# A change to a kernel

A Trainium2 kernel in raw Bass. Each change is traced through the code before it is run; then its result is given, and at the end why.

## The inputs

From the reference program:

~~~python
kernel_name = 'mk_gnn_resnorm_d4_gnn_r8_927f0b'
~~~

The reference program's inputs, by name, type and shape:

~~~text
x: float32 [12500, 64]
src: int32 [200000]
dst: int32 [200000]
edge_attr_64: float32 [200000, 64]
L0_gnn_W: float32 [64, 256]
L0_gnn_att_src: float32 [4, 64]
L0_gnn_att_dst: float32 [4, 64]
L0_gnn_bias: float32 [256]
L0_gnn_Wl: float32 [256, 64]
L0_gnn_bl: float32 [64]
L2_gnn_We_w: float32 [64, 64]
L2_gnn_We_b: float32 [64]
L2_gnn_eps: float32 [1, 1]
L2_gnn_W1: float32 [64, 128]
L2_gnn_b1: float32 [128]
L2_gnn_W2: float32 [128, 64]
L2_gnn_b2: float32 [64]
L3_gnn_Wl1: float32 [128, 64]
L3_gnn_bl1: float32 [128]
L3_gnn_Wr1: float32 [128, 64]
L3_gnn_Wl2: float32 [32, 128]
L3_gnn_bl2: float32 [32]
L3_gnn_Wr2: float32 [32, 128]
L3_gnn_Wl3: float32 [128, 32]
L3_gnn_bl3: float32 [128]
L3_gnn_Wr3: float32 [128, 32]
L3_gnn_Wl4: float32 [64, 128]
L3_gnn_bl4: float32 [64]
L3_gnn_Wr4: float32 [64, 128]
~~~

## The kernel

This version passes the check below. Parts that the changes do not touch are left out, as marked.

~~~python
import math
from contextlib import ExitStack
import concourse.bass as bass
from concourse import mybir
F32 = mybir.dt.float32
BF16 = mybir.dt.bfloat16
I32 = mybir.dt.int32
ALU = mybir.AluOpType
ACT = mybir.ActivationFunctionType
X_AXIS = mybir.AxisListType.X
P = 128
N_NODES = 12500
N_EDGES = 200000
D = 64
H = 4
HID = 128
LAT = 32
TILES = -(-N_NODES // P)
TAIL = N_NODES - (TILES - 1) * P
NPAD = TILES * P
C = 4
GE = P * C
SLOTS = 8
ROUNDS = -(-N_EDGES // (GE * SLOTS))
GROUPS = ROUNDS * SLOTS
FULL_GROUPS = N_EDGES // GE
EDGE_TAIL_P = (N_EDGES - FULL_GROUPS * GE) // C
TB = 7
BLOCKS = TILES // TB
HALF = TB * P // 2
NEG_SLOPE = 0.2
LN_EPS = 1e-5
GATW = H * D + H + 1
GAT_ROW = D + H
SLOTS_AT = TILES * 3 * D
assert BLOCKS * TB == TILES and SLOTS % 4 == 0 and SLOTS & (SLOTS - 1) == 0 and (N_EDGES - FULL_GROUPS * GE) % C == 0
class Chain:
    def __init__(self, eng, sem):
        self.eng, self.sem, self.base, self.it, self.per, self.n = eng, sem, 0, 0, 0, 0
    def loop(self, it, per):
        if self.per == 0:
            self.base += self.n
        self.it, self.per, self.n = it, per, 0
    def __call__(self, ins):
        self.n += 1
        ins.then_inc(self.sem, 1)
        self.eng.wait_ge(self.sem, (self.base + self.n) if self.per == 0 else self.it * self.per + (self.base + self.n))
    def close(self, trips):
        assert self.n == self.per, (self.n, self.per)
        self.base += trips * self.per
        self.it, self.per, self.n = 0, 0, 0
def build(nc, x, edge_attr, src_r, dst_r, dst_b, w, out):
    ctx = ExitStack()
    with ctx:
        def sb(name, shape, dt=F32):
            return ctx.enter_context(nc.sbuf_tensor(name, shape, dt))
        def sem(name):
            return ctx.enter_context(nc.semaphore(name))
        passes = [
            dict(name="gat", parts=1, n=GATW, row=GAT_ROW),
            dict(name="dev", parts=3, n=2 * D, row=6 * D),
            dict(name="gine", parts=1, n=2 * D, row=D),
            dict(name="sage1", parts=3, n=D, row=3 * D),
            dict(name="sage2", parts=3, n=LAT, row=3 * LAT),
# ... lines 65 to 67 left out
        for ps in passes:
            dt = F32 if ps["parts"] == 1 else BF16
            ps["dt"] = dt
            ps["table"] = nc.dram_tensor(f"table_{ps['name']}", (NPAD, ps["row"]), dt, kind="Internal").ap()
            ps["table_tiles"] = ps["table"].rearrange("(t p) w -> p t w", p=P)
            ps["table_done"] = sem(f"table_done_{ps['name']}")
            for key in ("first_hot", "first_agg", "first_acc", "rest_hot", "rest_agg", "rest_acc"):
                ps[key] = sem(f"{key}_{ps['name']}")
        STORING = ["gat", "gine", "sage1", "sage2", "sage3"]
        mlp, norm = ["gine", "sage1", "sage3"], ["gat", "dev", "gine", "sage4"]
        step_users = {"stack_ready": ["gat"] + mlp, "turned": ["gat"] + mlp, "copied": ["gat"] + mlp, "hidden": mlp,
                      "relued": mlp, "product": ["gat"] + mlp, "var_ready": norm, "std_ready": norm}
        step_sem = {key: sem(key) for key in step_users}
        def block_count(key, name, b):
            return b + (step_users[key].index(name) * BLOCKS + 1)
        gathered = [sem(f"gathered_{s}") for s in range(SLOTS)]
        idx_loaded = [sem(f"idx_loaded_{s}") for s in range(SLOTS)]
        slots_free = sem("slots_free")
        group_acc, rows_free, rows_cut = sem("group_acc"), sem("rows_free"), sem("rows_cut")
        dstb_free = sem("dstb_free")
        dstb_loaded = [sem(f"dstb_loaded_{s}") for s in range(2)]
        edges_loaded = [sem(f"edges_loaded_{s}") for s in range(SLOTS)]
        nodehot_ready, expand_done, expand_open = sem("nodehot_ready"), sem("expand_done"), sem("expand_open")
        logit_ready, weight_ready = sem("logit_ready"), sem("weight_ready")
        loaded, consts_ready, x_loaded = sem("loaded"), sem("consts_ready"), sem("x_loaded")
        prep_v, prep_t, span_in, span_red = sem("prep_v"), sem("prep_t"), sem("span_in"), sem("span_red")
        prep_done, score_t, score_c, score_m = sem("prep_done"), sem("score_t"), sem("score_c"), sem("score_m")
        range_in, range_red, self_in, self_exp = sem("range_in"), sem("range_red"), sem("self_in"), sem("self_exp")
        chain_sem, group_chain_sem = sem("vector_step"), sem("vector_group_step")
        out_done = sem("out_done")
        waits_passed = sem("waits_passed")
        score_mm, score_in, score_rows_free, group_numbers = sem("score_mm"), sem("score_in"), sem("score_rows_free"), sem("group_numbers")
        dev_in, dev_out = sem("dev_in"), sem("dev_out")
        pass_open = sem("pass_open")
        rows_ready = [None] + [sem(f"rows_ready_{k}") for k in range(1, len(passes) + 1)]
        X = sb("X", [P, TILES, D])
        ACC = sb("ACC", [P, TILES * GATW])
        DEG = sb("DEG", [P, TILES])
        RDEG = sb("RDEG", [P, TILES])
        DST = sb("DST", [P, (GROUPS + 1) * C])
        NODE = sb("NODE", [P, TILES])
        TBASE = sb("TBASE", [P, TILES])
        COL = sb("COL", [P, P])
        IDENT = sb("IDENT", [P, P])
        ZEROS = sb("ZEROS", [P, GATW], BF16)
        ZERO = ZEROS[:, 0:P]
        SPAN = sb("SPAN", [P, GROUPS + 1, 2], I32)
        SCHED = sb("SCHED", [P, BLOCKS + 2], I32)
# ... lines 116 to 123 left out
        msg = sb("msg", [P, 2, C, H * D])
        wparts = sb("wparts", [P, 2, C, 3, H + 1])
        lg = sb("lg", [P, 3, C, H])
        VALS = sb("VALS", [P, TILES, 3, 2 * H], BF16)
        ASRC = sb("ASRC", [P, TILES, 2 * H])
        WSELF = sb("WSELF", [P, TILES, H])
# ... lines 130 to 133 left out
        for k, ps in enumerate(passes):
# ... lines 135 to 144 left out
        score_rows = tmp_flat[:, 0:TB * GAT_ROW]
# ... lines 146 to 150 left out
        def early(rows, cols):
            at = used[0]
            used[0] += cols
            return ACC[0:rows, at:at + cols]
        W = early(D, H * D)
# ... lines 156 to 158 left out
        BD = early(P, 2 * P).rearrange("p (a k) -> p a k", a=2)
# ... lines 160 to 167 left out
        MST = sb("MST", [P, 2, D])
        CV = sb("CV", [P, D])
# ... lines 170 to 180 left out
        def psum(name, cols):
            return ctx.enter_context(nc.psum_tensor(name, [P, cols], F32))
# ... lines 183 to 188 left out
        ps_exp = ps_exp_all[:, 0:C * 2 * H].rearrange("p (c k) -> p c k", c=C)
        def flat(lo, n, cols):
            return ACC[:, lo * TILES:lo * TILES + TILES * cols].rearrange("p (t k) -> p t k", k=cols)
        acc_of = [flat(0, 0, ps["n"]) for ps in passes]
# ... lines 193 to 218 left out
        N_CONST = 16 * len(const_loads)
        N_X = 16
        block = ctx.enter_context(nc.Block())
        def upper_halves(ap):
            dims = ["a", "b", "c", "d"][:len(ap.shape) - 1]
            lead = " ".join(dims[:-1] + [""]) if len(dims) > 1 else ""
            last = dims[-1]
            axes = f"p {lead}"
            return ap.bitcast(BF16).rearrange(f"{axes}({last} two) -> {axes}{last} two", two=2)[(slice(None),) * len(ap.shape) + (1,)]
        def parts_of(n):
            return big[:, 0:n], big[:, TB * 2 * D:TB * 2 * D + n], tmp_flat[:, 2 * TB * D:2 * TB * D + n]
        def settle(eng):
            eng.sem_inc(waits_passed, 1)
        def load_span(eng, regs, g):
            eng.reg_load(regs, SPAN[0:1, bass.ds(g, 1), :].rearrange("p a b -> p (a b)"))
        def span(eng, regs):
            return (eng.snap(regs[0], min_val=0, max_val=TILES - 1), eng.snap(regs[1], min_val=1, max_val=TILES))
        def sweep(eng, one_round, finish, dense):
            with eng.Fori(0, BLOCKS) as b:
                r0 = eng.value_load(SCHED[0:1, bass.ds(b, 1)], min_val=0, max_val=ROUNDS)
                r1 = eng.value_load(SCHED[0:1, bass.ds(b + 1, 1)], min_val=0, max_val=ROUNDS)
                with eng.If(r0 < r1):
                    with eng.Fori(r0, r1) as r:
                        one_round(nc.s_assert_within(r, 0, ROUNDS - 1, skip_runtime_bounds_check_because="r < r1 <= ROUNDS"))
                last_block = eng.value_load(SCHED[0:1, BLOCKS + 1:BLOCKS + 2], min_val=0, max_val=BLOCKS)
                with eng.If(last_block.eq(b)):
                    finish()
                dense(b)
        @block.sync
        def _(sp):
            for dst, src in const_loads:
                sp.dma_start(dst, src).then_inc(loaded, 16)
            sp.dma_start(X[:, :, :], x.rearrange("(t p) d -> p t d", p=P)).then_inc(x_loaded, 16)
            def feed(k):
                ps = passes[k]
                def load_dst(s, g):
                    sp.wait_ge(dstb_free, g + 1)
                    sp.dma_start(dstb[:, s % 2, :], dst_b[bass.ds(g, 1), :].rearrange("a e -> (a e)").partition_broadcast(P)).then_inc(dstb_loaded[s % 2], 16)
                def one(i, s, edges):
                    g = i * SLOTS + s
                    sp.wait_ge(slots_free, g + (k * GROUPS + 1))
                    sp.dma_start(idx[:, s, :], src_r[:, bass.ds(g * C, C)]).then_inc(idx_loaded[s], 16)
                    if ps["name"] == "gat":
                        load_dst(s + 1, g + 1)
                    if ps["name"] == "gine":
                        if not edges:
                            sp.sem_inc(edges_loaded[s], 16)
                        else:
                            sp.dma_start(ps["buf"][0:edges, s, :, D:2 * D],
                                         edge_attr[bass.ds(g * GE, edges * C), :].rearrange("(p c) d -> p c d", c=C)).then_inc(edges_loaded[s], 16)
                if ps["name"] == "gat":
                    load_dst(0, 0)
                if ps["name"] != "gine":
                    with sp.Fori(0, ROUNDS) as i:
                        for s in range(SLOTS):
                            one(i, s, P)
                else:
                    with sp.Fori(0, ROUNDS - 1) as i:
                        for s in range(SLOTS):
                            one(i, s, P)
                    for s in range(SLOTS):
                        g = (ROUNDS - 1) * SLOTS + s
                        one(ROUNDS - 1, s, P if g < FULL_GROUPS else EDGE_TAIL_P if g == FULL_GROUPS else 0)
            with sp.Fori(0, BLOCKS) as b:
                sp.wait_ge(score_m, b + 1)
                sp.dma_start(passes[0]["table_tiles"][:, bass.ds(b * TB, TB), :],
                             score_rows.rearrange("p (t k) -> p t k", t=TB)).then_inc(passes[0]["table_done"], 16)
                sp.wait_ge(passes[0]["table_done"], b * 16 + 16)
                sp.sem_inc(score_rows_free, 1)
            for k in range(len(passes)):
                feed(k)
        @block.gpsimd
        def _(pool):
            pool.iota(COL[:, :], [[1, P]], base=0, channel_multiplier=0, allow_small_or_imprecise_dtypes=True).then_inc(consts_ready, 1)
            pool.iota(TBASE[:, :], [[P, TILES]], base=0, channel_multiplier=0, allow_small_or_imprecise_dtypes=True).then_inc(consts_ready, 1)
            pool.iota(NODE[:, :], [[P, TILES]], base=0, channel_multiplier=1, allow_small_or_imprecise_dtypes=True).then_inc(consts_ready, 1)
            pool.memset(IDENT[:, :], 0.0).then_inc(consts_ready, 1)
            pool.wait_ge(consts_ready, 4)
            pool.affine_select(out=IDENT[:, :], in_=IDENT[:, :], compare_op=ALU.not_equal, fill=1.0, base=0,
                               pattern=[[-1, P]], channel_multiplier=1).then_inc(consts_ready, 1)
            pool.wait_ge(span_in, 1)
            pool.iota(big[:, 0:GROUPS], [[1, GROUPS]], base=0, channel_multiplier=0, allow_small_or_imprecise_dtypes=True).then_inc(group_numbers, 1)
            pool.partition_all_reduce(extreme[:, :, :].rearrange("p a g -> p (a g)"), extreme[:, :, :].rearrange("p a g -> p (a g)"),
                                      P, bass.bass_isa.ReduceOp.max).then_inc(span_red, 1)
            pool.wait_ge(range_in, 1)
            pool.partition_all_reduce(rangev[:, :], rangev[:, :], P, bass.bass_isa.ReduceOp.max).then_inc(range_red, 1)
            for k, ps in enumerate(passes):
                pool.wait_ge(ps["table_done"], 16 * BLOCKS)
                buf = ps["buf"]
                with pool.Fori(0, ROUNDS) as i:
                    for s in range(SLOTS):
                        pool.wait_ge(slots_free, i * SLOTS + (k * GROUPS + s + 1))
                        pool.wait_ge(idx_loaded[s], i * 16 + (k * ROUNDS * 16 + 16))
                        settle(pool)
                        for c in range(C):
                            pool.indirect_dma_start(buf[:, s, c, 0:ps["row"]], None, ps["table"][:, :],
                                                    bass.IndirectOffsetOnAxis(idx[:, s, c:c + 1], 0)).then_inc(gathered[s], 16)
        def dense_tensor(pe, k, b):
            ps = passes[k]
            if ps["name"] in ("dev", "sage2", "sage4"):
                return
            pe.wait_ge(step_sem["stack_ready"], block_count("stack_ready", ps["name"], b))
            settle(pe)
            if ps["name"] == "gat":
                for j in range(2 * TB):
                    last = pe.transpose(ps_turn[:, j * P:(j + 1) * P], big[:, j * P:(j + 1) * P], IDENT[:, :])
                last.then_inc(step_sem["turned"], 1)
                pe.wait_ge(step_sem["copied"], block_count("copied", ps["name"], b))
                for j in range(TB):
                    for q in range(2):
                        last = pe.matmul(ps_out[:, j * D:(j + 1) * D], bigT[:, (2 * j + q) * P:(2 * j + q + 1) * P], MST[:, q, :],
                                         start=(q == 0), stop=(q == 1))
                last.then_inc(step_sem["product"], 1)
                return
            kdim = 2 * LAT if ps["name"] == "sage3" else 2 * D
            for j in range(TB):
                last = pe.transpose(ps_turn[0:kdim, j * P:(j + 1) * P], big[:, j * kdim:(j + 1) * kdim], IDENT[:, :])
            last.then_inc(step_sem["turned"], 1)
            wa = {"gine": W1S, "sage1": S1, "sage3": S3}[ps["name"]]
            wb = {"gine": W2, "sage1": S2, "sage3": S4}[ps["name"]]
            m = {"gine": D, "sage1": 2 * LAT, "sage3": 2 * D}[ps["name"]]
            pe.wait_ge(step_sem["copied"], block_count("copied", ps["name"], b))
            for q in range(2):
                last = pe.matmul(ps_hid[:, 512 * q:512 * q + HALF], wa[:, :], bigT[0:kdim, q * HALF:(q + 1) * HALF], start=True, stop=True)
            last.then_inc(step_sem["hidden"], 1)
            pe.wait_ge(step_sem["relued"], block_count("relued", ps["name"], b))
            for j in range(TB):
                last = pe.matmul(ps_out[:, j * m:(j + 1) * m], hid[:, j * P:(j + 1) * P], wb[:, :], start=True, stop=True)
            last.then_inc(step_sem["product"], 1)
        @block.tensor
        def _(pe):
            spans = [[pe.alloc_register(f"pe_lo{q}"), pe.alloc_register(f"pe_hi{q}")] for q in range(4)]
            rest, spread = pe.alloc_register("pe_rest"), pe.alloc_register("pe_spread")
            pe.wait_ge(loaded, N_CONST)
            pe.wait_ge(consts_ready, 5)
# ... lines 354 to 381 left out
            def pass_tensor(k):
                ps = passes[k]
                gat = ps["name"] == "gat"
                n, parts, buf = ps["n"], ps["parts"], ps["buf"]
                def aggregate(hot, s, done):
                    sums = ps_sums[s % 2]
                    if gat:
                        upper = upper_halves([*(onehots[:, q, :] for q in range(2)), onehot_rest_flat][hot])
                        for c in range(C):
                            for q in range(3):
                                pe.matmul(sums[:, H * D:H * D + (H if q else H + 1)], upper[:, c * P:(c + 1) * P],
                                          upper_halves(wparts[:, s % 2, c, q, 0:H if q else H + 1]),
                                          start=(c == 0 and q == 0), stop=(c == C - 1 and q == 2))
                    for c in range(C):
                        for q in range(parts):
                            if gat:
                                lhs, rhs = (onehot_rest if hot == 2 else onehot[hot])[:, c, :], msg[:, s % 2, c, :]
                            elif parts == 1:
                                lhs, rhs = onehot[hot][:, c, :], buf[:, s, c, 0:n]
                            else:
                                lhs, rhs = onehot_h[hot][:, c, :], buf[:, s, c, q * n:(q + 1) * n]
                            last = pe.matmul(sums[:, 0:H * D if gat else n], lhs, rhs, start=(c == 0 and q == 0), stop=(c == C - 1 and q == parts - 1))
                    last.then_inc(done, 1)
                def further_tiles(prev):
                    lo, hi = span(pe, spans[prev % 4])
                    with pe.If(lo + 1 < hi):
                        with pe.Fori(lo + 1, hi) as t:
                            pe.reg_add(rest, rest, 1)
                            pe.wait_ge(ps["rest_hot"], pe.snap(rest, min_val=1, max_val=GROUPS * TILES))
                            aggregate(2 if gat else prev % 2, prev, ps["rest_agg"])
                def expand(s, g):
                    pe.wait_ge(logit_ready, g + 1)
                    pe.matmul(ps_exp_all[:, 0:C * 2 * H], ZERO[:, :], ZERO[:, 0:C * 2 * H], start=True, stop=False)
                    lo, hi = span(pe, spans[s % 4])
                    with pe.Fori(lo, hi) as t:
                        pe.reg_add(spread, spread, 1)
                        pe.wait_ge(nodehot_ready, pe.snap(spread, min_val=1, max_val=GROUPS * TILES))
                        for c in range(C):
                            for q in range(3):
                                last = pe.matmul(ps_exp[:, c, :], nodehot[:, c * P:(c + 1) * P],
                                                 VALS[:, bass.ds(t, 1), q, :].rearrange("p a k -> p (a k)"),
                                                 start=False, stop=False)
                        last.then_inc(expand_done, 1)
                    pe.matmul(ps_exp_all[:, 0:C * 2 * H], ZERO[:, :], ZERO[:, 0:C * 2 * H],
                              start=False, stop=True).then_inc(expand_open, 1)
                def one_round(i):
                    for s in range(SLOTS):
                        g = i * SLOTS + s
                        if gat:
                            load_span(pe, spans[(s + 1) % 4], g + 1)
                            expand(s + 1, g + 1)
                        further_tiles((s - 1) % SLOTS)
                        if not gat:
                            load_span(pe, spans[s % 4], g)
                            pe.wait_ge(gathered[s], i * (16 * C) + (k * ROUNDS + 1) * 16 * C)
                            settle(pe)
                        if ps["name"] == "gine":
                            pe.wait_ge(edges_loaded[s], i * 16 + 16)
                            settle(pe)
                        pe.wait_ge(ps["first_hot"], g + 1)
                        settle(pe)
                        pe.wait_ge(group_acc, g + (k * GROUPS + (1 if gat else 0)))
                        settle(pe)
                        aggregate(s % 2, s, ps["first_agg"])
                for reg, value in ((rest, 0), (spans[3][0], 0), (spans[3][1], 1)):
                    pe.reg_mov(reg, value)
                pe.wait_ge(pass_open, k + 1)
                if gat:
                    pe.reg_mov(spread, 0)
                    pe.sem_inc(expand_done, 1)
                    load_span(pe, spans[0], 0)
                    expand(0, 0)
                pe.matmul(ps_agg[:, 0:n], ZERO[:, :], ZEROS[:, 0:n], start=True, stop=True).then_inc(ps["first_agg"], 1)
                sweep(pe, one_round, lambda: further_tiles(SLOTS - 1), lambda b: dense_tensor(pe, k, b))
            for k in range(len(passes)):
                pass_tensor(k)
        @block.scalar
        def _(act):
            with act.Fori(0, BLOCKS) as b:
                act.wait_ge(score_t, b + 1)
                act.activation(bigT[0:D, 0:TB * P], ps_turn[0:D, 0:TB * P], ACT.Copy).then_inc(score_c, 1)
            act.wait_ge(self_in, 1)
            act.activation(WSELF[:, :, :], WSELF[:, :, :], ACT.Exp).then_inc(self_exp, 1)
            def one_round(i):
                for s in range(SLOTS):
                    act.wait_ge(logit_ready, i * SLOTS + (s + 2))
                    act.activation(wparts[:, s % 2, :, 0, 0:H], lg[:, 2, :, :], ACT.Exp).then_inc(weight_ready, 1)
            def dense_scalar(k, b):
                ps = passes[k]
                name = ps["name"]
                if name == "gat":
                    act.wait_ge(step_sem["turned"], block_count("turned", ps["name"], b))
                    act.activation(bigT[:, :], ps_turn[:, 0:TB * H * D], ACT.Copy).then_inc(step_sem["copied"], 1)
                if name in ("gine", "sage1", "sage3"):
                    kdim = 2 * LAT if name == "sage3" else 2 * D
                    bias = {"gine": b1, "sage1": sb1, "sage3": sb3}[name]
                    act.wait_ge(step_sem["turned"], block_count("turned", ps["name"], b))
                    act.activation(bigT[0:kdim, 0:TB * P], ps_turn[0:kdim, 0:TB * P], ACT.Copy).then_inc(step_sem["copied"], 1)
                    act.wait_ge(step_sem["hidden"], block_count("hidden", ps["name"], b))
                    act.activation(hid.rearrange("p (q n) -> p q n", q=2),
                                   ps_hid.rearrange("p (q n) -> p q n", q=2)[:, :, 0:HALF], ACT.Relu,
                                   bias=bias[:, :]).then_inc(step_sem["relued"], 1)
                if name == "dev":
                    act.wait_ge(dev_in, b + 1)
                    act.activation(tmp[:, 1, 0:TB * D], tmp[:, 1, 0:TB * D], ACT.Sqrt).then_inc(dev_out, 1)
                if name in ("gat", "dev", "gine", "sage4"):
                    act.wait_ge(step_sem["var_ready"], block_count("var_ready", ps["name"], b))
                    act.activation(small[:, 2, 0:TB], small[:, 1, 0:TB], ACT.Sqrt).then_inc(step_sem["std_ready"], 1)
                act.wait_ge(rows_ready[k + 1], b + 1)
                if name == "sage4":
                    act.dma_start(out[bass.ds(b * (TB * P), TB * P), :].rearrange("(t p) d -> p t d", p=P),
                                  X[:, bass.ds(b * TB, TB), :]).then_inc(out_done, 16)
                    return
                nxt = passes[k + 1]
                source = X[:, bass.ds(b * TB, TB), :]
                if name in STORING:
                    source, cols = ps["rows"], nxt["row"] // 3
                    with act.If(b > 0):
                        act.wait_ge(nxt["table_done"], act.snap(b * 16, min_val=16, max_val=16 * BLOCKS))
                        settle(act)
                    for q in range(3):
                        act.activation(source[:, :, q * cols:(q + 1) * cols],
                                       upper_halves(parts_of(TB * cols)[q]).rearrange("p (t k) -> p t k", t=TB), ACT.Copy).then_inc(rows_cut, 1)
                    act.wait_ge(rows_cut, b * 3 + (STORING.index(name) * BLOCKS * 3 + 3))
                    act.sem_inc(rows_free, 1)
                act.dma_start(nxt["table_tiles"][:, bass.ds(b * TB, TB), :], source).then_inc(nxt["table_done"], 16)
            for k in range(len(passes)):
                if k == 0:
                    sweep(act, one_round, lambda: None, lambda b: dense_scalar(0, b))
                else:
                    with act.Fori(0, BLOCKS) as b:
                        dense_scalar(k, b)
            act.wait_ge(out_done, 16 * BLOCKS)
        def same(dst, src):
            return nc.vector.tensor_scalar(dst, src, 1.0, None, ALU.mult)
        def dense_vector(ve, step, k, split, b):
            ps = passes[k]
            name, acc = ps["name"], acc_of[k]
            def blocked(ap, b):
                return ap[:, bass.ds(b * TB, TB), :]
            def view(buf, cols):
                return buf.rearrange("p (t k) -> p t k", t=TB) if cols is None else buf[:, 0:TB * cols].rearrange("p (t k) -> p t k", t=TB)
            def bcast(ap, cols):
                return ap.unsqueeze(2).broadcast_to([P, TB, cols])
            def row(ap, cols=D):
                return ap.unsqueeze(1).broadcast_to([P, TB, cols])
# ... lines 528 to 541 left out
            def store_parts(cols):
                v = parts_of(TB * cols)
                for q in range(2):
                    step(ve.tensor_tensor(v[q + 1], v[q], upper_halves(v[q]), ALU.subtract))
                ve.sem_inc(rows_ready[k + 1], 1)
            if name in STORING:
                ve.wait_ge(rows_free, b + (STORING.index(name) * BLOCKS + 1))
            y = view(tmp[:, 0, :], D)
            a = blocked(acc, b)
# ... lines 551 to 643 left out
        @block.vector
        def _(ve):
            step = Chain(ve, chain_sem)
            group_step = Chain(ve, group_chain_sem)
            spans = [[ve.alloc_register(f"ve_lo{q}"), ve.alloc_register(f"ve_hi{q}")] for q in range(4)]
            rest, spread = ve.alloc_register("ve_rest"), ve.alloc_register("ve_spread")
            step(ve.memset(ZEROS[:, :], 0.0))
            step(ve.memset(BD[:, :, :], 0.0))
# ... lines 652 to 741 left out
            def split(value, dst, part_axis):
                for q in range(3):
                    step(ve.tensor_copy(part_axis(dst, q), value))
                    if q < 2:
                        step(ve.tensor_tensor(value, value, part_axis(dst, q), ALU.subtract))
# ... lines 747 to 751 left out
            def pass_vector(k):
# ... lines 753 to 756 left out
                oh = onehot if ps["parts"] == 1 else onehot_h
                def hot(q, cols, t):
                    return ve.scalar_tensor_tensor(onehot_rest if q == 2 else oh[q], DST[:, bass.ds(cols, C)].unsqueeze(2).broadcast_to([P, C, P]),
                                                   TBASE[:, bass.ds(t, 1)], COL[:, :].unsqueeze(1).broadcast_to([P, C, P]),
                                                   ALU.subtract, ALU.is_equal)
                def add(t, q):
                    a = acc[:, bass.ds(t, 1), :]
                    return ve.tensor_tensor(a, a, ps_sums[q][:, 0:n].unsqueeze(1), ALU.add)
                def sum_last(s, g):
                    prev = (s - 1) % SLOTS
                    lo, hi = span(ve, spans[prev % 4])
                    ve.wait_ge(ps["first_agg"], g + 1)
                    add(lo, prev % 2).then_inc(ps["first_acc"], 1)
                    ve.wait_ge(ps["first_acc"], g + 1)
                    settle(ve)
                    with ve.If(lo + 1 < hi):
                        with ve.Fori(lo + 1, hi) as t:
                            hot(2 if gat else prev % 2, g * C, t).then_inc(ps["rest_hot"], 1)
                            ve.reg_add(rest, rest, 1)
                            count = ve.snap(rest, min_val=1, max_val=GROUPS * TILES)
                            ve.wait_ge(ps["rest_agg"], count)
                            add(t, prev % 2).then_inc(ps["rest_acc"], 1)
                            ve.wait_ge(ps["rest_acc"], count)
                            settle(ve)
                def edge_values(s, g, i):
                    group_step(ve.tensor_tensor(lg[:, 0, :, :], ps_exp[:, :, 0:H], buf[:, s, :, D:D + H], ALU.add))
                    group_step(ve.scalar_tensor_tensor(lg[:, 1, :, :], lg[:, 0, :, :], NEG_SLOPE, lg[:, 0, :, :], ALU.mult, ALU.max))
                    group_step(ve.tensor_tensor(lg[:, 2, :, :], lg[:, 1, :, :], ps_exp[:, :, H:2 * H], ALU.add))
                    ve.sem_inc(logit_ready, 1)
                def messages(s, g):
                    group_step(ve.tensor_tensor(wparts[:, s % 2, :, 2, 0:H], wparts[:, s % 2, :, 1, 0:H],
                                                upper_halves(wparts[:, s % 2, :, 1, 0:H]), ALU.subtract))
                    group_step(ve.tensor_tensor(msg[:, s % 2, :, 0:H * D].rearrange("p c (h d) -> p c h d", h=H),
                                                buf[:, s, :, 0:D].unsqueeze(2).broadcast_to([P, C, H, D]),
                                                wparts[:, s % 2, :, 0, 0:H].unsqueeze(3).broadcast_to([P, C, H, D]), ALU.mult))
                def spread_dst(i, s):
                    lo, hi = span(ve, spans[s % 4])
                    ve.wait_ge(dstb_loaded[s % 2], i * (SLOTS // 2 * 16) + (16 * (s // 2) + 16))
                    settle(ve)
                    with ve.Fori(lo, hi) as t:
                        ve.wait_ge(expand_done, ve.snap(spread, min_val=1, max_val=GROUPS * TILES + 1))
                        ve.tensor_scalar(nodehot[:, :], dstb[:, s % 2, :], NODE[:, bass.ds(t, 1)], None, ALU.is_equal).then_inc(nodehot_ready, 1)
                        ve.reg_add(spread, spread, 1)
                def one_round(i):
                    group_step.loop(i, SLOTS * 6 if gat else 0)
                    for s in range(SLOTS):
                        g = i * SLOTS + s
                        if gat:
                            load_span(ve, spans[(s + 1) % 4], g + 1)
                            ve.wait_ge(expand_open, g + 1)
                            ve.sem_inc(dstb_free, 1)
                            ve.wait_ge(gathered[s], i * (16 * C) + (k * ROUNDS + 1) * 16 * C)
                            edge_values(s, g, i)
                            spread_dst(i, s + 1)
                        else:
                            load_span(ve, spans[s % 4], g)
                        lo, hi = span(ve, spans[s % 4])
                        hot(s % 2, g * C + C, lo).then_inc(ps["first_hot"], 1)
                        if gat:
                            ve.wait_ge(weight_ready, g + 1)
                            group_step(ve.tensor_tensor(wparts[:, s % 2, :, 1, 0:H], wparts[:, s % 2, :, 0, 0:H],
                                                        upper_halves(wparts[:, s % 2, :, 0, 0:H]), ALU.subtract))
                        sum_last(s, g)
                        if gat:
                            messages(s, g)
                        ve.sem_inc(group_acc, 1)
                        ve.sem_inc(slots_free, 1)
                    if gat:
                        assert group_step.n == group_step.per
                def finish():
                    sum_last(0, GROUPS)
                step(ve.memset(ACC[:, 0:TILES * n], 0.0))
                for reg, value in ((rest, 0), (spans[3][0], 0), (spans[3][1], 1)):
                    ve.reg_mov(reg, value)
                if gat:
                    ve.reg_mov(spread, 1)
                    ve.wait_ge(score_rows_free, BLOCKS + 1)
                    settle(ve)
                    ve.sem_inc(logit_ready, 1)
                if name == "gine":
                    step(ve.tensor_scalar(epsb[:, :], epsb[:, :], 1.0, None, ALU.add))
                ve.sem_inc(pass_open, 1)
                if gat:
                    load_span(ve, spans[0], 0)
                    spread_dst(0, 0)
                per = {"gat": 24, "dev": 19, "gine": 17, "sage1": 6, "sage2": 5, "sage3": 6, "sage4": 11}[name]
                def dense(b):
                    step.loop(b, per)
                    dense_vector(ve, step, k, split, b)
                sweep(ve, one_round, finish, dense)
# ... lines 847 to 849 left out
WEIGHTS = ["L0_gnn_W", "L0_gnn_att_src", "L0_gnn_att_dst", "L0_gnn_bias", "L0_gnn_Wl", "L0_gnn_bl",
# ... lines 851 to 853 left out
def kernel(**inputs):
# ... lines 855 to 870 left out
    aps = {name: nc.dram_tensor(name, a.shape, mybir.dt.from_np(a.dtype), kind="ExternalInput").ap()
           for name, a in arrays.items()}
    out = nc.dram_tensor("out", (NPAD, D), F32, kind="ExternalOutput").ap()
# ... lines 874 to 877 left out
~~~

## The check

Each version is built for the chip and then run in the instruction-level simulator with its race detector on. The run must end, and the outputs must be finite and agree with the reference within bounds. A version can fail by a data race, a semaphore race, a deadlock, NaN or inf, wrong values, a read of memory that it has not written, or a refusal by the build. The simulator fills memory that was never written with NaN and refuses most reads of bytes that still belong to an earlier tile.

## Change 1, to the kernel above

~~~diff
--- before.py
+++ after.py
@@ -70,7 +70,6 @@
             ps["dt"] = dt
             ps["table"] = nc.dram_tensor(f"table_{ps['name']}", (NPAD, ps["row"]), dt, kind="Internal").ap()
             ps["table_tiles"] = ps["table"].rearrange("(t p) w -> p t w", p=P)
-            ps["table_done"] = sem(f"table_done_{ps['name']}")
             for key in ("first_hot", "first_agg", "first_acc", "rest_hot", "rest_agg", "rest_acc"):
                 ps[key] = sem(f"{key}_{ps['name']}")
         STORING = ["gat", "gine", "sage1", "sage2", "sage3"]
@@ -80,10 +79,12 @@
         step_sem = {key: sem(key) for key in step_users}
         def block_count(key, name, b):
             return b + (step_users[key].index(name) * BLOCKS + 1)
+        table_done = sem("table_done")
         gathered = [sem(f"gathered_{s}") for s in range(SLOTS)]
         idx_loaded = [sem(f"idx_loaded_{s}") for s in range(SLOTS)]
         slots_free = sem("slots_free")
-        group_acc, rows_free, rows_cut = sem("group_acc"), sem("rows_free"), sem("rows_cut")
+        rows_free, rows_cut, messages_ready = sem("rows_free"), sem("rows_cut"), sem("messages_ready")
+        score_sum, score_leaky, weight_rest = sem("score_sum"), sem("score_leaky"), sem("weight_rest")
         dstb_free = sem("dstb_free")
         dstb_loaded = [sem(f"dstb_loaded_{s}") for s in range(2)]
         edges_loaded = [sem(f"edges_loaded_{s}") for s in range(SLOTS)]
@@ -93,7 +94,7 @@
         prep_v, prep_t, span_in, span_red = sem("prep_v"), sem("prep_t"), sem("span_in"), sem("span_red")
         prep_done, score_t, score_c, score_m = sem("prep_done"), sem("score_t"), sem("score_c"), sem("score_m")
         range_in, range_red, self_in, self_exp = sem("range_in"), sem("range_red"), sem("self_in"), sem("self_exp")
-        chain_sem, group_chain_sem = sem("vector_step"), sem("vector_group_step")
+        chain_sem = sem("vector_step")
         out_done = sem("out_done")
         waits_passed = sem("waits_passed")
         score_mm, score_in, score_rows_free, group_numbers = sem("score_mm"), sem("score_in"), sem("score_rows_free"), sem("group_numbers")
@@ -231,6 +232,17 @@
             eng.sem_inc(waits_passed, 1)
         def load_span(eng, regs, g):
             eng.reg_load(regs, SPAN[0:1, bass.ds(g, 1), :].rearrange("p a b -> p (a b)"))
+        def load_spans(eng, spans, s, g):
+            if s % 4 == 0:
+                for q in range(2):
+                    eng.reg_mov(spans[5][q], spans[3][q])
+                eng.reg_load([reg for pair in spans[0:5] for reg in pair], SPAN[0:1, bass.ds(g, 5), :].rearrange("p a b -> p (a b)"))
+        def this_span(eng, spans, s):
+            return span(eng, spans[s % 4])
+        def next_span(eng, spans, s):
+            return span(eng, spans[s % 4 + 1])
+        def last_span(eng, spans, s):
+            return span(eng, spans[s % 4 - 1 if s % 4 else 5])
         def span(eng, regs):
             return (eng.snap(regs[0], min_val=0, max_val=TILES - 1), eng.snap(regs[1], min_val=1, max_val=TILES))
         def sweep(eng, one_round, finish, dense):
@@ -282,8 +294,8 @@
             with sp.Fori(0, BLOCKS) as b:
                 sp.wait_ge(score_m, b + 1)
                 sp.dma_start(passes[0]["table_tiles"][:, bass.ds(b * TB, TB), :],
-                             score_rows.rearrange("p (t k) -> p t k", t=TB)).then_inc(passes[0]["table_done"], 16)
-                sp.wait_ge(passes[0]["table_done"], b * 16 + 16)
+                             score_rows.rearrange("p (t k) -> p t k", t=TB)).then_inc(table_done, 16)
+                sp.wait_ge(table_done, b * 16 + 16)
                 sp.sem_inc(score_rows_free, 1)
             for k in range(len(passes)):
                 feed(k)
@@ -303,7 +315,7 @@
             pool.wait_ge(range_in, 1)
             pool.partition_all_reduce(rangev[:, :], rangev[:, :], P, bass.bass_isa.ReduceOp.max).then_inc(range_red, 1)
             for k, ps in enumerate(passes):
-                pool.wait_ge(ps["table_done"], 16 * BLOCKS)
+                pool.wait_ge(table_done, 16 * BLOCKS * (k + 1))
                 buf = ps["buf"]
                 with pool.Fori(0, ROUNDS) as i:
                     for s in range(SLOTS):
@@ -347,7 +359,7 @@
             last.then_inc(step_sem["product"], 1)
         @block.tensor
         def _(pe):
-            spans = [[pe.alloc_register(f"pe_lo{q}"), pe.alloc_register(f"pe_hi{q}")] for q in range(4)]
+            spans = [[pe.alloc_register(f"pe_lo{q}"), pe.alloc_register(f"pe_hi{q}")] for q in range(6)]
             rest, spread = pe.alloc_register("pe_rest"), pe.alloc_register("pe_spread")
             pe.wait_ge(loaded, N_CONST)
             pe.wait_ge(consts_ready, 5)
@@ -402,17 +414,15 @@
                                 lhs, rhs = onehot_h[hot][:, c, :], buf[:, s, c, q * n:(q + 1) * n]
                             last = pe.matmul(sums[:, 0:H * D if gat else n], lhs, rhs, start=(c == 0 and q == 0), stop=(c == C - 1 and q == parts - 1))
                     last.then_inc(done, 1)
-                def further_tiles(prev):
-                    lo, hi = span(pe, spans[prev % 4])
+                def further_tiles(prev, lo, hi):
                     with pe.If(lo + 1 < hi):
                         with pe.Fori(lo + 1, hi) as t:
                             pe.reg_add(rest, rest, 1)
                             pe.wait_ge(ps["rest_hot"], pe.snap(rest, min_val=1, max_val=GROUPS * TILES))
                             aggregate(2 if gat else prev % 2, prev, ps["rest_agg"])
-                def expand(s, g):
+                def expand(g, lo, hi):
                     pe.wait_ge(logit_ready, g + 1)
                     pe.matmul(ps_exp_all[:, 0:C * 2 * H], ZERO[:, :], ZERO[:, 0:C * 2 * H], start=True, stop=False)
-                    lo, hi = span(pe, spans[s % 4])
                     with pe.Fori(lo, hi) as t:
                         pe.reg_add(spread, spread, 1)
                         pe.wait_ge(nodehot_ready, pe.snap(spread, min_val=1, max_val=GROUPS * TILES))
@@ -427,20 +437,21 @@
                 def one_round(i):
                     for s in range(SLOTS):
                         g = i * SLOTS + s
+                        load_spans(pe, spans, s, g)
                         if gat:
-                            load_span(pe, spans[(s + 1) % 4], g + 1)
-                            expand(s + 1, g + 1)
-                        further_tiles((s - 1) % SLOTS)
-                        if not gat:
-                            load_span(pe, spans[s % 4], g)
+                            expand(g + 1, *next_span(pe, spans, s))
+                        further_tiles((s - 1) % SLOTS, *last_span(pe, spans, s))
+                        if gat:
+                            pe.wait_ge(messages_ready, g * 2 + 2)
+                        else:
                             pe.wait_ge(gathered[s], i * (16 * C) + (k * ROUNDS + 1) * 16 * C)
-                            settle(pe)
+                        settle(pe)
                         if ps["name"] == "gine":
                             pe.wait_ge(edges_loaded[s], i * 16 + 16)
                             settle(pe)
                         pe.wait_ge(ps["first_hot"], g + 1)
                         settle(pe)
-                        pe.wait_ge(group_acc, g + (k * GROUPS + (1 if gat else 0)))
+                        pe.wait_ge(ps["first_acc"], g + 1)
                         settle(pe)
                         aggregate(s % 2, s, ps["first_agg"])
                 for reg, value in ((rest, 0), (spans[3][0], 0), (spans[3][1], 1)):
@@ -450,9 +461,9 @@
                     pe.reg_mov(spread, 0)
                     pe.sem_inc(expand_done, 1)
                     load_span(pe, spans[0], 0)
-                    expand(0, 0)
+                    expand(0, *span(pe, spans[0]))
                 pe.matmul(ps_agg[:, 0:n], ZERO[:, :], ZEROS[:, 0:n], start=True, stop=True).then_inc(ps["first_agg"], 1)
-                sweep(pe, one_round, lambda: further_tiles(SLOTS - 1), lambda b: dense_tensor(pe, k, b))
+                sweep(pe, one_round, lambda: further_tiles(SLOTS - 1, *span(pe, spans[3])), lambda b: dense_tensor(pe, k, b))
             for k in range(len(passes)):
                 pass_tensor(k)
         @block.scalar
@@ -496,15 +507,14 @@
                 source = X[:, bass.ds(b * TB, TB), :]
                 if name in STORING:
                     source, cols = ps["rows"], nxt["row"] // 3
-                    with act.If(b > 0):
-                        act.wait_ge(nxt["table_done"], act.snap(b * 16, min_val=16, max_val=16 * BLOCKS))
-                        settle(act)
+                    act.wait_ge(table_done, b * 16 + (k + 1) * BLOCKS * 16)
+                    settle(act)
                     for q in range(3):
                         act.activation(source[:, :, q * cols:(q + 1) * cols],
                                        upper_halves(parts_of(TB * cols)[q]).rearrange("p (t k) -> p t k", t=TB), ACT.Copy).then_inc(rows_cut, 1)
                     act.wait_ge(rows_cut, b * 3 + (STORING.index(name) * BLOCKS * 3 + 3))
                     act.sem_inc(rows_free, 1)
-                act.dma_start(nxt["table_tiles"][:, bass.ds(b * TB, TB), :], source).then_inc(nxt["table_done"], 16)
+                act.dma_start(nxt["table_tiles"][:, bass.ds(b * TB, TB), :], source).then_inc(table_done, 16)
             for k in range(len(passes)):
                 if k == 0:
                     sweep(act, one_round, lambda: None, lambda b: dense_scalar(0, b))
@@ -644,8 +654,7 @@
         @block.vector
         def _(ve):
             step = Chain(ve, chain_sem)
-            group_step = Chain(ve, group_chain_sem)
-            spans = [[ve.alloc_register(f"ve_lo{q}"), ve.alloc_register(f"ve_hi{q}")] for q in range(4)]
+            spans = [[ve.alloc_register(f"ve_lo{q}"), ve.alloc_register(f"ve_hi{q}")] for q in range(6)]
             rest, spread = ve.alloc_register("ve_rest"), ve.alloc_register("ve_spread")
             step(ve.memset(ZEROS[:, :], 0.0))
             step(ve.memset(BD[:, :, :], 0.0))
@@ -762,14 +771,15 @@
                 def add(t, q):
                     a = acc[:, bass.ds(t, 1), :]
                     return ve.tensor_tensor(a, a, ps_sums[q][:, 0:n].unsqueeze(1), ALU.add)
-                def sum_last(s, g):
+                def sum_last(s, g, lo, hi, frees=True):
                     prev = (s - 1) % SLOTS
-                    lo, hi = span(ve, spans[prev % 4])
+                    ve.wait_ge(ps["first_acc"], g + 1)
+                    settle(ve)
                     ve.wait_ge(ps["first_agg"], g + 1)
                     add(lo, prev % 2).then_inc(ps["first_acc"], 1)
-                    ve.wait_ge(ps["first_acc"], g + 1)
-                    settle(ve)
                     with ve.If(lo + 1 < hi):
+                        ve.wait_ge(ps["first_acc"], g + 2)
+                        settle(ve)
                         with ve.Fori(lo + 1, hi) as t:
                             hot(2 if gat else prev % 2, g * C, t).then_inc(ps["rest_hot"], 1)
                             ve.reg_add(rest, rest, 1)
@@ -778,19 +788,9 @@
                             add(t, prev % 2).then_inc(ps["rest_acc"], 1)
                             ve.wait_ge(ps["rest_acc"], count)
                             settle(ve)
-                def edge_values(s, g, i):
-                    group_step(ve.tensor_tensor(lg[:, 0, :, :], ps_exp[:, :, 0:H], buf[:, s, :, D:D + H], ALU.add))
-                    group_step(ve.scalar_tensor_tensor(lg[:, 1, :, :], lg[:, 0, :, :], NEG_SLOPE, lg[:, 0, :, :], ALU.mult, ALU.max))
-                    group_step(ve.tensor_tensor(lg[:, 2, :, :], lg[:, 1, :, :], ps_exp[:, :, H:2 * H], ALU.add))
-                    ve.sem_inc(logit_ready, 1)
-                def messages(s, g):
-                    group_step(ve.tensor_tensor(wparts[:, s % 2, :, 2, 0:H], wparts[:, s % 2, :, 1, 0:H],
-                                                upper_halves(wparts[:, s % 2, :, 1, 0:H]), ALU.subtract))
-                    group_step(ve.tensor_tensor(msg[:, s % 2, :, 0:H * D].rearrange("p c (h d) -> p c h d", h=H),
-                                                buf[:, s, :, 0:D].unsqueeze(2).broadcast_to([P, C, H, D]),
-                                                wparts[:, s % 2, :, 0, 0:H].unsqueeze(3).broadcast_to([P, C, H, D]), ALU.mult))
-                def spread_dst(i, s):
-                    lo, hi = span(ve, spans[s % 4])
+                    if frees:
+                        ve.sem_inc(slots_free, 1)
+                def spread_dst(i, s, lo, hi):
                     ve.wait_ge(dstb_loaded[s % 2], i * (SLOTS // 2 * 16) + (16 * (s // 2) + 16))
                     settle(ve)
                     with ve.Fori(lo, hi) as t:
@@ -798,33 +798,39 @@
                         ve.tensor_scalar(nodehot[:, :], dstb[:, s % 2, :], NODE[:, bass.ds(t, 1)], None, ALU.is_equal).then_inc(nodehot_ready, 1)
                         ve.reg_add(spread, spread, 1)
                 def one_round(i):
-                    group_step.loop(i, SLOTS * 6 if gat else 0)
                     for s in range(SLOTS):
                         g = i * SLOTS + s
-                        if gat:
-                            load_span(ve, spans[(s + 1) % 4], g + 1)
-                            ve.wait_ge(expand_open, g + 1)
-                            ve.sem_inc(dstb_free, 1)
-                            ve.wait_ge(gathered[s], i * (16 * C) + (k * ROUNDS + 1) * 16 * C)
-                            edge_values(s, g, i)
-                            spread_dst(i, s + 1)
-                        else:
-                            load_span(ve, spans[s % 4], g)
-                        lo, hi = span(ve, spans[s % 4])
+                        load_spans(ve, spans, s, g)
+                        lo, _ = this_span(ve, spans, s)
+                        if not gat:
+                            hot(s % 2, g * C + C, lo).then_inc(ps["first_hot"], 1)
+                            sum_last(s, g, *last_span(ve, spans, s))
+                            continue
+                        weights = [wparts[:, s % 2, :, q, 0:H] for q in range(3)]
+                        ve.wait_ge(expand_open, g + 1)
+                        ve.sem_inc(dstb_free, 1)
+                        ve.wait_ge(gathered[s], i * (16 * C) + (k * ROUNDS + 1) * 16 * C)
+                        ve.tensor_tensor(lg[:, 0, :, :], ps_exp[:, :, 0:H], buf[:, s, :, D:D + H], ALU.add).then_inc(score_sum, 1)
                         hot(s % 2, g * C + C, lo).then_inc(ps["first_hot"], 1)
-                        if gat:
-                            ve.wait_ge(weight_ready, g + 1)
-                            group_step(ve.tensor_tensor(wparts[:, s % 2, :, 1, 0:H], wparts[:, s % 2, :, 0, 0:H],
-                                                        upper_halves(wparts[:, s % 2, :, 0, 0:H]), ALU.subtract))
-                        sum_last(s, g)
-                        if gat:
-                            messages(s, g)
-                        ve.sem_inc(group_acc, 1)
-                        ve.sem_inc(slots_free, 1)
-                    if gat:
-                        assert group_step.n == group_step.per
+                        ve.wait_ge(score_sum, g + 1)
+                        ve.scalar_tensor_tensor(lg[:, 1, :, :], lg[:, 0, :, :], NEG_SLOPE, lg[:, 0, :, :], ALU.mult, ALU.max).then_inc(score_leaky, 1)
+                        ve.wait_ge(score_leaky, g + 1)
+                        ve.tensor_tensor(lg[:, 2, :, :], lg[:, 1, :, :], ps_exp[:, :, H:2 * H], ALU.add).then_inc(logit_ready, 1)
+                        spread_dst(i, s + 1, *next_span(ve, spans, s))
+                        ve.wait_ge(weight_ready, g + 1)
+                        ve.tensor_tensor(weights[1], weights[0], upper_halves(weights[0]), ALU.subtract).then_inc(weight_rest, 1)
+                        ve.tensor_tensor(msg[:, s % 2, :, :].rearrange("p c (h d) -> p c h d", h=H),
+                                         buf[:, s, :, 0:D].unsqueeze(2).broadcast_to([P, C, H, D]),
+                                         weights[0].unsqueeze(3).broadcast_to([P, C, H, D]), ALU.mult).then_inc(messages_ready, 1)
+                        ve.wait_ge(weight_rest, g + 1)
+                        ve.tensor_tensor(weights[2], weights[1], upper_halves(weights[1]), ALU.subtract).then_inc(messages_ready, 1)
+                        sum_last(s, g, *last_span(ve, spans, s))
+                    ve.wait_ge(ps["first_acc"], i * SLOTS + (SLOTS + 1))
+                    settle(ve)
                 def finish():
-                    sum_last(0, GROUPS)
+                    sum_last(0, GROUPS, *span(ve, spans[3]), frees=False)
+                    ve.wait_ge(ps["first_acc"], GROUPS + 2)
+                    settle(ve)
                 step(ve.memset(ACC[:, 0:TILES * n], 0.0))
                 for reg, value in ((rest, 0), (spans[3][0], 0), (spans[3][1], 1)):
                     ve.reg_mov(reg, value)
@@ -835,10 +841,11 @@
                     ve.sem_inc(logit_ready, 1)
                 if name == "gine":
                     step(ve.tensor_scalar(epsb[:, :], epsb[:, :], 1.0, None, ALU.add))
+                ve.sem_inc(ps["first_acc"], 1)
                 ve.sem_inc(pass_open, 1)
                 if gat:
                     load_span(ve, spans[0], 0)
-                    spread_dst(0, 0)
+                    spread_dst(0, 0, *span(ve, spans[0]))
                 per = {"gat": 24, "dev": 19, "gine": 17, "sage1": 6, "sage2": 5, "sage3": 6, "sage4": 11}[name]
                 def dense(b):
                     step.loop(b, per)
~~~

### Trace

**Step 1. The hunks.**
- Seven `table_done_*` semaphores become one `table_done`.
- `group_acc` and `group_chain_sem` go. `messages_ready`, `score_sum`, `score_leaky` and `weight_rest` come.
- `load_spans` and three selectors use six register pairs and read five `SPAN` rows at once.
- SP, Pool and Activation waits on `table_done` use running totals.
- PE: `further_tiles` and `expand` take `lo, hi`. The aggregate waits on `messages_ready` (gat) and `first_acc` in place of `group_acc`.
- Activation: the `If(b > 0)` around the table wait goes.
- Vector: `sum_last` waits on `first_acc` before its add rather than after. The gat body is inlined with messages before `sum_last`. `slots_free` moves into `sum_last`. `first_acc` gets an opening increment.

**Step 2. The single `table_done`.** Constants: TILES 98, BLOCKS 14, ROUNDS 49, GROUPS 392. One table adds 14·16 = 224. SP waits `b * 16 + 16` after each score DMA, so one is in flight at a time. Pool waits 224(k+1).

Can a DMA for another table fill a wait? The gat pass (k=0) waits `b * 16 + (k + 1) * BLOCKS * 16`: 224 at b=0, 336 at b=7, 432 at b=13, each being every earlier DMA in full. The Trainium skill warns that two DMAs sharing a semaphore can meet a partial count. Pass dev is not in `STORING`, so its 14 DMAs may overlap, but the next waits ask for 672, the full sum of three tables.

Could dev's first increment arrive while gat's last DMA is in flight, so that Pool's 448 is met early? Dev's b=0 DMA waits `rows_ready`. That follows vector rounds waiting on `first_agg`, hence on `gathered`, hence on Pool having passed 448. This needs block 0 to own a round; with 200000 edges over 12500 nodes, an empty first block of 896 nodes is not plausible. Closed for these inputs.

**Step 3. Rows buffer.** At b=0 Activation now also waits 224(k+1), the table of the current pass. That total was already reached before this pass's gathers, so no cycle arises.

**Step 4. Span registers.** At s=0 `spans[5]` takes `spans[3]` and pairs 0..4 take rows g..g+4.
- First trip: `spans[3]` is (0,1), so `last_span` is (0,1).
- s=1 gives `spans[0]`, row g-1. s=3: `next_span` is `spans[4]`, row g+1.
- s=4: `spans[5]` takes the old `spans[3]`, row 3, which is g-1; rows 4..8 load.
- Last trip: g=388 loads 388..392, and `SPAN` has 393 rows. In bounds, and row 392 was already read by the old g+1 load.

At `finish`, `spans[3]` is row 391. The preload of `spans[0]` in gat is overwritten with the same row. `snap` is taken after each load. Whether `reg_load` takes ten registers, or `reg_mov` a register source, is not decided by the printed lines; nothing printed refuses either.

**Step 5. `first_acc` arithmetic.** It opens at 1. `sum_last(g)` waits g+1, the opening plus g adds, so the add of g-1 has landed before another read-modify-write of `acc`. The rest branch waits g+2, including its own first add, and then waits each `rest_acc`. Each round ends waiting 8i+9, that is 1 + 8(i+1): 9 at i=0, 393 at i=48. `finish` waits 394 = 1 + 393 adds. So `dense` never reads `acc` before the adds land.

**Step 6. PSUM reuse.** `aggregate(g)` overwrites `ps_sums[g % 2]`, last read by adds for g-2 in `sum_last(g-1)`. PE waits `first_acc` g+1, which covers only the first add there. What about the further-tile adds of g-2, which `group_acc` used to cover? PE also waits `first_hot` g+1. `hot(g)` is issued only after `sum_last(g-1)` returned, and its loop ends on `ve.wait_ge(ps["rest_acc"], count)`. Closed by `first_hot`.

In the rest path PE overwrites `ps_sums[prev % 2]` after `rest_hot`; that hot follows the wait g+2, so the first add has read the bank.

New overlap in gat: `aggregate(g)` can run beside the add of g-1. These use different members of `ps_sums`. Their allocation is left out, but non-gat rounds already let the same pair overlap, because `hot(g)` precedes `sum_last(g)` and the old count was only g. A shared bank there would be the collision described in the Trainium skill's PSUM page. In gat 261 columns fit in 512.

**Step 7. `messages_ready`.** Two increments per group; PE waits 2g+2: 2, 4, and 784 at g=391. Could `msg(g+1)` supply the missing increment of `weights[2]` of g? Both are Vector instructions, and the Trainium skill gives Vector a strict FIFO queue with updates on completion. In group g+1 the Vector also waits for `score_sum`, `score_leaky` and `weight_ready` of later work. The count cannot be met out of turn.

**Step 8. Message buffers.** Messages now precede `sum_last(g)`. Does writing `msg[s % 2]` for g overtake PE reading group g-2? `sum_last(g-1)` waited `first_agg` g, that is `aggregate(g-2)` (the opening matmul counts one), and `rest_agg` for its further tiles. Both are finished. `wparts` plane 0, written by Activation, follows `logit_ready` of g, which is later still. Planes 1 and 2 follow `weight_ready`. Reads of plane 0 by the Vector in g-2 end before `messages_ready`, hence before that `first_agg`. Closed.

**Step 9. Vector read-after-write.** The Trainium skill says program order does not make this safe. lg0→lg1 waits `score_sum`, lg1→lg2 `score_leaky`, plane 1→plane 2 `weight_rest`, and plane 0 waits `weight_ready`. `msg` reads plane 0, not plane 1. lg1 is rewritten in g+1 after lg2's completion, through `logit_ready` and `weight_ready`. `ps_exp` is rewritten by `expand(g+1)` after `logit_ready` g+2, now posted by the lg2 instruction itself on completion.

**Step 10. `slots_free`.** One increment per group as before; `finish` has `frees=False`, so totals match. The increment for g follows `first_agg` g+1 and the rest loop, so PE has finished with slot g-1. The Vector's `buf` read for g-1 ended before `messages_ready` 2g, which PE awaited. The add still in flight reads no slot.

**Step 11. Deadlock.** Gat, g=0: PE expands 0 (logit opening 1), opens `first_agg`, then expands 1 after lg2. Vector spreads 1, makes messages, and adds on `first_agg` 1. PE then needs `messages_ready` 2 and `first_acc` 1, both independent of `aggregate(0)`. In the middle, PE's `further_tiles` waits on a hot from `sum_last(g)`; what the Vector needs from PE to reach it, `expand(g+1)`, `aggregate(g-1)` and any earlier trips, PE issues before that wait. No cycle. In the last round `expand(392)` pairs with `spread_dst` for slot 8, as the dst feed loads 393 rows.

**Step 12. Weighing.** Every removed wait has a replacement. The riskiest access is `aggregate(g)` overwriting a bank that further-tile adds may still read; `pe.wait_ge(ps["first_hot"], g + 1)` closes it. What remains is the builder's handling of the ten-register load and the omitted lines. The forecast is a pass.

Verdict before the run: it passes the check (chance of passing: 85 in 100).

### Result

The version passed the check.

## Why change 1 passed

A near version failed with a data race:

~~~text
RaceCondition: Single-core race (core 0)
WRITE(ACC) without proper synchronization with prior op READ(ACC) which is PE instruction #15545, but this WRITE is only synchronized with PE instructions through #15544. The current op is SDMA packets on SWDGE queue 0 (qPoolDynamic) engines 0,1,2,3,4,5,6,7,8,9,10,11,12,13,14,15 (#1756 on engine 0).
Prior Instruction I-3118 :  PE Matmult wait:S[rest_hot_dev]>=R[PE_PE_pe_rest_snap_3115] out=[dt.float32@ps_agg_set:[[512, 128], [1, 128]]] in=[dt.bfloat16@ACC_set+48384:[[51156, 128], [1, 128]], dt.bfloat16@onehots_set+1024:[[2048, 128], [1, 128]]] start_tensor_calc=True stop_tensor_calc=False tile_size=(128, 128) tile_position=(0, 0) 
[cut]
~~~

From that version to this one:

~~~diff
--- before.py
+++ after.py
@@ -772,5 +772,5 @@
                     a = acc[:, bass.ds(t, 1), :]
                     return ve.tensor_tensor(a, a, ps_sums[q][:, 0:n].unsqueeze(1), ALU.add)
-                def sum_last(s, g, lo, hi):
+                def sum_last(s, g, lo, hi, frees=True):
                     prev = (s - 1) % SLOTS
                     ve.wait_ge(ps["first_acc"], g + 1)
@@ -778,5 +778,4 @@
                     ve.wait_ge(ps["first_agg"], g + 1)
                     add(lo, prev % 2).then_inc(ps["first_acc"], 1)
-                    ve.sem_inc(slots_free, 1)
                     with ve.If(lo + 1 < hi):
                         ve.wait_ge(ps["first_acc"], g + 2)
@@ -790,4 +789,6 @@
                             ve.wait_ge(ps["rest_acc"], count)
                             settle(ve)
+                    if frees:
+                        ve.sem_inc(slots_free, 1)
                 def spread_dst(i, s, lo, hi):
                     ve.wait_ge(dstb_loaded[s % 2], i * (SLOTS // 2 * 16) + (16 * (s // 2) + 16))
@@ -828,5 +829,5 @@
                     settle(ve)
                 def finish():
-                    sum_last(0, GROUPS, *span(ve, spans[3]))
+                    sum_last(0, GROUPS, *span(ve, spans[3]), frees=False)
                     ve.wait_ge(ps["first_acc"], GROUPS + 2)
                     settle(ve)
~~~

The change moves the slot release into `sum_last`, where it could most easily have broken. `sum_last(s, g)` finishes group g-1, and outside the gat pass PE may read that group's slot more than once: in `aggregate(s, ...)` for the first tile and again in each trip of `further_tiles`. Here `ve.sem_inc(slots_free, 1)` stands after the rest loop, whose trips pass `ve.wait_ge(ps["rest_agg"], count)`. Pool's next gather into the slot is therefore ordered after all of those reads.

The near version incremented right after the first add, with `first_agg` the only PE count awaited. The message fits: the unsynchronised PE read waits on `rest_hot_dev`, so it is a further-tile matmul, and the SWDGE write is ordered only through #15544, one instruction before #15545. The write is likely Pool's gather into that slot; the message gives its queue but not its instruction.

The near version's `finish` also released, giving 393 increments per pass against 392 groups; `frees=False` restores 392. That part alone was not run. The kernel before the change released in `one_round`, after `sum_last` returned, and not in `finish`.

The rule comes from the code and the message: a release by a `sem_inc` on another engine than the last reader's must follow a wait that covers that reader's completion.

On a chip. No chip run of this version is shown, and a pass in the simulator leaves that open.

The trace in hindsight. The forecast was right. Step 10 decided it: it tied the release to `first_agg` g+1 and the rest loop, and `frees=False` to the total. Step 12 ranked the PSUM bank reuse riskiest; the near run failed at the slot release instead. Recounted: 224, 336, 432, 448 and 672 in step 2; 8i+9, 393 and 394 in step 5; 784 in step 7; 393 `dstb` loads in step 11.

Step 2 rested on a guess that block 0 owns a round and on left-out lines around `rows_ready`; step 6 on the left-out PSUM allocation. The pass settles for this run the ten-register load and register-to-register move doubted in step 4.

To carry over. When a buffer release moves inside a helper, check that it follows the wait for every reader, including a conditional second loop, and that calls of the helper outside the main loop do not add releases.
